# A change to a kernel

A Trainium2 kernel in raw Bass. Each change is traced through the code before it is run; then its result is given, and at the end why.

## The inputs

From the reference program:

~~~python
kernel_name = 'mk_flamingo_gated_d2_seqx_r4_d0dbe0'
~~~

The reference program's inputs, by name, type and shape:

~~~text
x: float32 [4, 512, 512]
ctx_512: float32 [4, 512, 128]
g_xattn: float32 [2]
g_ffn: float32 [2]
L0_ffn_w_gate: float32 [512, 8]
L0_ffn_w_gate_up: float32 [8, 512, 512]
L0_ffn_w_down: float32 [8, 256, 512]
L0_ffn_w_sh_gate_up: float32 [512, 2048]
L0_ffn_w_sh_down: float32 [1024, 512]
L1_ffn_gate_w: float32 [512, 32]
L1_ffn_wg: float32 [32, 512, 192]
L1_ffn_wu: float32 [32, 512, 192]
L1_ffn_wd: float32 [32, 192, 512]
L1_ffn_sg: float32 [512, 384]
L1_ffn_su: float32 [512, 384]
L1_ffn_sd: float32 [384, 512]
~~~

## The kernel

This version passes the check below. Parts that the changes do not touch are left out, as marked.

~~~python
from contextlib import ExitStack
import concourse.bass as bass
from concourse import mybir
ALU = mybir.AluOpType
ACT = mybir.ActivationFunctionType
AX = mybir.AxisListType
F32 = mybir.dt.float32
F32R = mybir.dt.float32r
I32 = mybir.dt.int32
P = 128
B, S, H = 4, 512, 512
TOK = B * S
TT = TOK // P
TPB = S // P
QH, KVH = 32, 8
D = H // QH
G = QH // KVH
KVD = KVH * D
EPS = 1e-5
UNITS = B * KVH
# ... lines 21 to 34 left out
RING_ORDER = [entry for k in range(KVH) for entry in ring_order(k)]
RING_BANK = {entry: i % 3 for i, entry in enumerate(RING_ORDER)}
RING_BANK[RING_ORDER[-1]] = 1
def make_attention(nc, layer, t):
    x = t["x"]
    with ExitStack() as ctx:
        def sb(name, shape, dt=F32):
            return ctx.enter_context(nc.sbuf_tensor(f"{name}_{layer}", shape, dt))
        def sem(name):
            return t["sem"]("attn_" + name)
        score_ps = ctx.enter_context(nc.psum_tensor(f"score_ps_{layer}", [P, 2, 2, S], F32))
        ring_ps = ctx.enter_context(nc.psum_tensor(f"ring_ps_{layer}", [P, 3, S], F32))
        out_ps = ctx.enter_context(nc.psum_tensor(f"out_ps_{layer}", [P, S], F32))
        xh = sb("xh", [P, TPB, 2, KVH, PAIR])
        ctx_tok = sb("ctx_tok", [P, TT, KVD])
        ctx_T = sb("ctx_T", [P, 2, TOK])
        k_hi, k_lo = sb("k_hi", [P, 2, TOK], F32R), sb("k_lo", [P, 2, TOK], F32R)
        v_ones = sb("v_ones", [P, RING, TPB, 32])
        stats, mean_var, rstd, minus_half = t["stats"], t["mean_var"], t["rstd"], t["minus_half"]
        gate_raw = sb("gate_raw", [P, 2])
        gate = t["gates"]
        q_raw = sb("q_raw", [P, 2, S])
        q_hi, q_lo = sb("q_hi", [P, 2, 2, S], F32R), sb("q_lo", [P, 2, 2, S], F32R)
        no_max = sb("no_max", [P // 4, 2, S])
        q_turned = sb("q_turned", [P, RING, 2, S], F32R)
        k_turned = sb("k_turned", [P, RING, S], F32R)
        maxima = sb("maxima", [P, 2, TPB, G])
        max_parts = sb("max_parts", [P, 2, TPB, 2 * G], F32R)
        max_rows = sb("max_rows", [2 * G, 2, S], F32R)
        probs = sb("probs", [P, 2, 2, 2, S])
# ... lines 65 to 76 stand in the diff
        max_placed = [sem("max_placed_even"), sem("max_placed_odd")]
# ... lines 78 to 87 stand in the diff
                step(B, k)
        def stage(b, k, lag):
            if isinstance(b, int) and not 0 <= b * KVH + k - lag < UNITS:
                return None
            return b * KVH + (k - lag)
        def batch_head(b, k, lag):
            return b + (k - lag) // KVH, (k - lag) % KVH
# ... lines 95 to 101 stand in the diff
            lag, n = LAG_MAX - (i + AHEAD) // SLOTS, (i + AHEAD) % SLOTS
            return lag, n, stage(b, k, lag)
        def ring(k, what, i=0):
            return ring_ps[:, RING_BANK[k, what, i], :]
# ... lines 106 to 126 stand in the diff
                    sp.nop(nofuse=True)
                if past(b, k, 2):
                    sp.wait_ge(placed[k % 2], b * (16 * PLACES * KVH // 2) + 16 * PLACES * (k // 2))
                    sp.nop(nofuse=True)
                half, rows = k // 4, slice((k % 4) * PAIR, (k % 4 + 1) * PAIR)
                for part, src in ((0, k_hi), (1, k_lo), (2, k_hi)):
# ... lines 133 to 139 stand in the diff
                                 ).then_inc(placed[k % 2], 16)
            def place_max(b, k):
                if (u := stage(b, k, LAG_NEG)) is None:
# ... lines 143 to 146 left out
                    sp.dma_start(q_turned[3 + 4 * part:P:64, slot, :, :].bitcast(F32),
                                 max_rows[part * G:(part + 1) * G, par, :].bitcast(F32)).then_inc(max_placed[par], 16)
            def step(b, k):
# ... lines 150 to 156 stand in the diff
            pool.memset(no_max[:], 0.0).then_inc(filled, 1)
            pool.memset(k_turned[:].bitcast(F32), -1.0).then_inc(filled, 1)
            pool.memset(v_ones[:], 0.0).then_inc(pool_set, 1)
# ... lines 160 to 162 left out
            def root(b, n=0):
                tiles = slice(b * TPB, (b + 1) * TPB)
                pool.wait_ge(ln_var, n + b + 1)
                pool.tensor_tensor(out=rstd[:, tiles], in0=mean_var[:, tiles, 1], in1=minus_half[:, tiles], op=ALU.pow
                                   ).then_inc(ln_rstd, 1)
            def put_v(b, k):
# ... lines 169 to 171 left out
                if past(b, k, LAG_MAX + RING):
                    pool.wait_ge(pv_done, TPB * u + (TPB - TPB * RING))
                    pool.nop(nofuse=True)
                pool.tensor_copy(v_ones[:, (k - LAG_MAX) % RING, :, 0:D], ctx_tok[:, bass.ds(bb * TPB, TPB), g * D:(g + 1) * D]
                                 ).then_inc(v_ready, 1)
            def split_max(b, k):
# ... lines 178 to 181 left out
                if past(b, k, LAG_NEG + 2):
                    pool.wait_ge(max_turned, u + (-1))
                pool.nop(nofuse=True)
                pool.tensor_copy(max_parts[:, par, :, 0:G], maxima[:, par, :, :]).then_inc(max_hi, 1)
                pool.wait_ge(max_hi, u + 1)
                pool.nop(nofuse=True)
                pool.tensor_tensor(out=max_parts[:, par, :, G:2 * G], in0=maxima[:, par, :, :],
                                   in1=max_parts[:, par, :, 0:G].bitcast(F32), op=ALU.subtract).then_inc(max_split, 1)
            def split_q(b, k):
                if (turn := turn_of(b, k)) is None:
                    return
                pair, half = (k + 3) // 2 % 2, (k + 3) // 4 % 2
                pool.wait_ge(q_copied, turn + 1)
                if past(b, k, 5):
                    for par in range(2):
                        pool.wait_ge(placed[par], b * (16 * PLACES * KVH // 2) + 32 * PLACES * ((k + 3) // 4 - 1))
# ... lines 198 to 204 stand in the diff
            def add_x(b, k):
                if (u := stage(b, k, LAG_OUT)) is None:
                    return
                bb, g = batch_head(b, k, LAG_OUT)
                xu = x[:, bass.ds(bb * TPB, TPB), g * (G * D):(g + 1) * (G * D)]
                pool.wait_ge(out_read, u + 1)
                pool.nop(nofuse=True)
                pool.tensor_tensor(out=xu, in0=xu, in1=scaled[:].rearrange("p (c h) d -> p c (h d)", c=TPB), op=ALU.add
# ... lines 213 to 225 stand in the diff
                put_v(b, k)
                split_q(b, k)
# ... lines 228 to 234 stand in the diff
            def ring_bank_free(b, k, what, i=0):
                at = RING_ORDER.index((k, what, i))
                for back in range(1, len(RING_ORDER)):
                    k0, what, i = RING_ORDER[at - back]
                    if RING_BANK[k0, what, i] != RING_BANK[RING_ORDER[at]]:
                        continue
                    b0, k0 = (b, k0) if back <= at else (b, k0 - KVH)
                    if isinstance(b0, int) and b0 * KVH + k0 < -KVH:
                        return
                    if what == "max":
                        _, n, u = max_place(b0, k0, i)
                        if u is not None:
                            return pe.wait_ge(max_taken, SLOTS * u + n + 1)
                    elif what == "neg":
                        if (u := stage(b0, k0, LAG_NEG)) is not None:
                            return pe.wait_ge(max_copied, u + 1)
# ... lines 251 to 257 stand in the diff
                    return
                pe.wait_ge(ln_done, b * TPB + (TPB if k < 4 else 2 * TPB))
# ... lines 260 to 264 left out
                mm.then_inc(q_turns, 1)
# ... lines 266 to 284 left out
            def score_for_max(b, k, i):
# ... lines 286 to 290 left out
                if n == 0:
                    pe.wait_ge(placed[par], 16 * PLACES * ((u + 2 - par) // 2) if isinstance(u, int) else
                               b * (16 * PLACES * KVH // 2) + 16 * PLACES * ((k - lag) // 2 + 1))
# ... lines 294 to 297 left out
            def score_for_exp(b, k, c, pair, a):
# ... lines 299 to 305 left out
                if a == 1 and (past(b, k, lag + 1) or n >= 2):
# ... lines 307 to 312 left out
            def probs_times_v(b, k, c):
                if (u := stage(b, k, LAG_EXP)) is None:
                    return
                if c == 0:
                    pe.wait_ge(v_ready, u + 1)
                    if past(b, k, LAG_EXP + 1):
# ... lines 319 to 326 left out
            def step(b, k):
                for d in range(SLOTS // 2):
                    c, pair = d // 2, d % 2
                    score_for_max(b, k, 2 * d)
                    score_for_exp(b, k, c + 1, pair, 1)
                    score_for_exp(b, k, c + 1, pair, 0)
                    score_for_max(b, k, 2 * d + 1)
                    if pair == 1:
                        probs_times_v(b, k, c)
                    if d == TURN_NEG_AT:
                        turn_max(b, k)
                    if d == TURN_Q_AT:
# ... lines 339 to 358 stand in the diff
                    return
                par = (k - LAG_NEG) % 2
                act.wait_ge(max_turned, u + 1)
                if past(b, k, LAG_NEG + 2):
                    act.wait_ge(max_placed[par], 16 * u + (0 if par == 0 else -16))
                act.activation(max_rows[:, par, :], ring(k, "neg")[0:2 * G, :], ACT.Copy).then_inc(max_copied, 1)
            def exp(b, k, c, pair):
# ... lines 366 to 368 left out
                if past(b, k, LAG_EXP + 1) or c >= 2:
# ... lines 370 to 372 left out
            def copy_out(b, k):
# ... lines 374 to 376 left out
                if past(b, k, LAG_OUT + 1):
                    act.wait_ge(out_turned, u + 0)
                act.activation(out_rows[:], out_ps[:], ACT.Copy).then_inc(out_copied, 1)
            def step(b, k):
                for n in range(2 * TPB):
                    exp(b, k, n // 2, n % 2)
                    if n == COPY_OUT_AT:
                        copy_out(b, k)
                    if n == COPY_NEG_AT:
# ... lines 386 to 402 stand in the diff
                dve.tensor_scalar(var, var, EPS, None, ALU.add).then_inc(ln_var, 1)
            def normalize(b, c):
                tile = slice(b * TPB + c, b * TPB + c + 1) if isinstance(b, int) else bass.ds(b * TPB + c, 1)
                dve.tensor_scalar(xh[:, c, :, :, :].rearrange("p a u e -> p u a e"),
# ... lines 407 to 431 stand in the diff
                    return
                par, c, h = (k - lag) % 2, n // G, n % G
                if n == 0 and past(b, k, lag + 2):
# ... lines 435 to 438 left out
            def scale_out(b, k):
# ... lines 440 to 445 left out
                if past(b, k, LAG_OUT + 1):
                    dve.wait_ge(x_added, u + 0)
# ... lines 448 to 467 stand in the diff
SOFT_SEMS = ("gathered_a", "gathered_b", "accumulated_a", "accumulated_b")
def make_ffn(nc, layer, t):
# ... lines 470 to 479 left out
    EVERY, DOWN = (4 * HC, 0) if layer == 0 else (3, TPB * FC)
# ... lines 481 to 484 left out
    with ExitStack() as ctx:
        def sb(name, shape, dt=F32):
            return ctx.enter_context(nc.sbuf_tensor(f"{name}_f{layer}", shape, dt))
        def sem(name):
            return t["sem"]("ffn_" + name)
        def soft_sem(name):
            return t["soft_sems"][layer][name]
        def dram(name, shape, dt=F32):
            return nc.dram_tensor(f"{name}_f{layer}", shape, dt, kind="Internal").ap()
        bank = ctx.enter_context(nc.psum_tensor(f"bank_f{layer}", [P, 8, 512], F32))
        xh_rows = dram("xh_rows", (ROWS, H))
        acc_rows = t["out"] if layer == 1 else dram("acc_rows", (ROWS, H))
        sched_dram = dram("sched_dram", (P, 3), I32)
        stats, mean_var, rstd, minus_half = t["stats"], t["mean_var"], t["rstd"], t["minus_half"]
        with ExitStack() as first_use:
            xh = first_use.enter_context(nc.sbuf_tensor(f"xh_f{layer}", [P, 2, TPB, H], F32))
        x_parts = sb("x_parts", [P, 2, HC, S], F32R)
        w_router = sb("w_router", [P, HC, E])
        logits_T = sb("logits_T", [E, S])
        logits = sb("logits", [P, TT, E])
        with ExitStack() as first_use:
            first_use.enter_context(nc.sbuf_tensor(f"w_gu_even_f{layer}", [P, HC, 2 * F], F32))
            slot_hot = first_use.enter_context(nc.sbuf_tensor(f"slot_hot_f{layer}", [P, HOTS, P], F32R))
            tile_hot = first_use.enter_context(nc.sbuf_tensor(f"tile_hot_f{layer}", [P, HOTS, 3, P], F32R))
# ... lines 509 to 527 left out
        ones_e, before, before_n = sb("ones_e", [P, E]), sb("before", [P, E]), sb("before_n", [P, E])
# ... lines 529 to 534 left out
        if layer == 1:
            w_sh_down = sb("w_sh_down", [P, FC, H])
        with ExitStack() as first_use:
            def sb_first(name, shape):
                return first_use.enter_context(nc.sbuf_tensor(f"{name}_f{layer}", shape, F32))
            w_sh_gate, w_sh_up = sb_first("w_sh_gate", [P, HC, FS]), sb_first("w_sh_up", [P, HC, FS])
            if layer == 0:
                w_sh_down = sb_first("w_sh_down", [P, FC, H])
            xT = sb_first("xT", [P, HC, TOK])
            silu_T, h_T = sb_first("silu_T", [P, NBK, S]), sb_first("h_T", [P, FC, S])
            w_sh_parts = first_use.enter_context(nc.sbuf_tensor(f"w_sh_parts_f{layer}", [P, 2, 2, HC, P], F32R))
# ... lines 546 to 549 left out
        ln_stats, ln_var, ln_rstd, ln_done = sem("ln_stats"), sem("ln_var"), sem("ln_rstd"), sem("ln_done")
        weights_in, spare_stored, const_set = (sem(n) for n in ("weights_in", "spare_stored", "const_set"))
        router_in = sem("router_in")
        xh_stored = [sem("xh_stored_even"), sem("xh_stored_odd")]
        xt_turned, xt_copied, lT_done, lT_copied, l_turned, logits_in = (sem(n) for n in
            ("xt_turned", "xt_copied", "lT_done", "lT_copied", "l_turned", "logits_in"))
        shifted, activated, chain = sem("shifted"), sem("activated"), sem("chain")
        mask_ready, ranked, ranks_read, y0_added = sem("mask_ready"), sem("ranked"), sem("ranks_read"), sem("y0_added")
        sched_ready, sched_out, sched_in = sem("sched_ready"), sem("sched_out"), sem("sched_in")
        places_ready, slot_hot_made, tile_hot_made, hot_used = (sem(n) for n in
            ("places_ready", "slot_hot_made", "tile_hot_made", "hot_used"))
        table_ready = sem("table_ready")
        gu_done, silu_done, h_done, y_done, y_read = (sem(n) for n in ("gu_done", "silu_done", "h_done", "y_done", "y_read"))
        acc_set, expert_w = sem("acc_set"), sem("expert_w")
        in_cols, gathered, xg_turned, xg_copied = sem("in_cols"), [soft_sem("gathered_a"), soft_sem("gathered_b")], sem("xg_turned"), sem("xg_copied")
        egu_done, esilu_done, eh_done, eh_turned, eh_copied, ey_done, ey_copied = (sem(n) for n in
            ("egu_done", "esilu_done", "eh_done", "eh_turned", "eh_copied", "ey_done", "ey_copied"))
        gu_hi_done, gu_split, dn_hi_done, dn_split, xg_hi, eh_hi = (sem(n) for n in
            ("gu_hi_done", "gu_split", "dn_hi_done", "dn_split", "xg_hi", "eh_hi"))
        sx_hi, sx_split, sw_hi, sw_split = sem("sx_hi"), sem("sx_split"), sem("sw_hi"), sem("sw_split")
        gate_done = sem("gate_done")
        out_cols = sem("out_cols")
# ... lines 572 to 577 left out
        def _(sp):
# ... lines 579 to 601 left out
            sp.dma_start(acc_rows[0:S, :].rearrange("(n p) d -> p n d", p=P), x[:, 0:TPB, :]).then_inc(acc_set, 16)
# ... lines 603 to 626 left out
        def _(pool):
            pool.wait_ge(ln_var, 1)
            pool.tensor_tensor(out=rstd[:, TT - TPB:TT], in0=mean_var[:, TT - TPB:TT, 1], in1=minus_half[:, TT - TPB:TT],
                               op=ALU.pow).then_inc(ln_rstd, 1)
# ... lines 631 to 697 left out
            def step(i, half, others=None):
                if others is None:
                    others = others_landed(i - 2)
                pool.wait_ge(xg_turned, i + 3)
                gather(i + 4, half)
                scatter(i - 2, half, others)
# ... lines 704 to 723 left out
        def _(pe):
# ... lines 725 to 871 left out
            def step(i, half):
                e_down, e_next = expert_of(i - 2), expert_of(i + 1)
                turn_h(i - 1, 1 - half)
                turn_x(i + 2, half)
                down(i - 2, half, e_down)
                gate_up(i + 1, 1 - half, e_next)
# ... lines 878 to 903 left out
        def _(act):
# ... lines 905 to 934 left out
            def shared_x_hi(g):
                act.wait_ge(gu_done, g * FC)
                act.activation(x_parts[:, 0, :, :], xT[:, :, g * S:(g + 1) * S], ACT.Copy).then_inc(sx_hi, 1)
# ... lines 938 to 1007 left out
            def step(i, half):
                late = split_of(i - 1)
                with act.If(late != 0):
                    gu_hi(late, 1)
                silu(i, half)
                h_hi(i - 1, 1 - half)
                x_hi(i + 2, half)
                e = split_of(i)
                with act.If(e != 0):
                    gu_hi(e, 0)
                y_out(i - 2, half)
                with act.If(late != 0):
                    dn_hi(late)
# ... lines 1021 to 1051 left out
        def _(dve):
            def normalize(i):
                if i >= 2 * TPB:
                    dve.wait_ge(xt_turned, i - 2 * TPB + 1)
                    dve.wait_ge(xh_stored[i // TPB % 2], 16 * (i // (2 * TPB)))
                if i == TT - TPB:
                    dve.wait_ge(ln_rstd, 1)
                dve.tensor_scalar(xh[:, (i // TPB) % 2, i % TPB, :], x[:, i, :], mean_var[:, i, 0:1], rstd[:, i:i + 1],
                                  ALU.subtract, ALU.mult).then_inc(ln_done, 1)
# ... lines 1061 to 1063 left out
            for i in last:
                dve.bn_stats(stats[:, i, :], x[:, i, :]).then_inc(ln_stats, 1)
            dve.wait_ge(ln_stats, TPB)
            for i in last:
                dve.bn_aggr(mean_var[:, i, :], stats[:, i, :]).then_inc(ln_stats, 1)
            dve.wait_ge(ln_stats, 2 * TPB)
# ... lines 1070 to 1084 left out
            if layer == 0:
                dve.wait_ge(logits_in, B)
                then(dve.tensor_reduce(stat1[:], logits[:], AX.X, ALU.max))
                dve.tensor_tensor(above[:], logits[:], over_e(stat1), ALU.subtract).then_inc(shifted, 1)
# ... lines 1089 to 1148 left out
            def experts_ended():
                then(dve.tensor_copy(ends_i[:], ends_f[:]))
                then(dve.tensor_scalar(before[:], ends_f[:], tile_f[:, 0:1], None, ALU.is_le))
                then(dve.tensor_tensor(before_n[:], before[:], tiles_f[:], ALU.mult))
                then(dve.tensor_reduce(ncol[:, 0:1], before[:], AX.X, ALU.add))
                then(dve.tensor_reduce(ncol[:, 1:2], before_n[:], AX.X, ALU.add))
            def next_expert():
                then(dve.tensor_scalar(next_e[:], ncol[:, 0:1], 1.0, None, ALU.add))
                then(dve.tensor_scalar(has_next[:], next_e[:], float(E), None, ALU.is_lt))
                then(dve.tensor_tensor(next_e[:], next_e[:], has_next[:], ALU.mult))
                then(dve.tensor_tensor(has_next[:], ncol[:, 1:2], tile_f[:], ALU.is_equal))
            def schedule_of():
                then(dve.tensor_tensor(sched_f[:, 1:2], next_e[:], has_next[:], ALU.mult))
                then(dve.tensor_scalar(sched_f[:, 0:1], ncol[:, 0:1], float(E - 1), None, ALU.min))
                then(dve.tensor_scalar(turns_i[:, 0:1], ends_i[:, E - 1:E], 1, None, ALU.logical_shift_right))
                then(dve.tensor_scalar(turns_i[:, 1:2], turns_i[:, 0:1], 2.0, -1.0, ALU.mult, ALU.add))
                then(dve.tensor_scalar(turns_i[:, 2:3], turns_i[:, 0:1], 2.0, -2.0, ALU.mult, ALU.add))
            def turn_counts():
                then(dve.tensor_scalar(turns_i[:, 3:4], turns_i[:, 0:1], -1.0, None, ALU.add))
                then(dve.tensor_scalar(turns_i[:, 3:4], turns_i[:, 3:4], 1, None, ALU.logical_shift_right))
                then(dve.tensor_scalar(turns_i[:, 4:5], turns_i[:, 0:1], 1, 1, ALU.bitwise_and, ALU.bitwise_xor))
                then(dve.tensor_scalar(turns_i[:, 5:6], turns_i[:, 0:1], 2.0, -4.0, ALU.mult, ALU.add))
            def last_tokens():
                then(dve.tensor_scalar(first_to[:], cum_t[:, :, TT - 1], float(P), None, ALU.min))
                then(dve.tensor_scalar(last_from[:], tiles_f[:], float(P), float(-P), ALU.mult, ALU.add))
                then(dve.tensor_tensor(total_t[:], cum_t[:], over_t(last_from), ALU.is_le))
                then(dve.tensor_reduce(last_from[:], total_t[:], AX.X, ALU.add))
            def first_tokens():
                then(dve.tensor_tensor(total_t[:], cum_t[:], over_t(first_to), ALU.is_lt))
                then(dve.tensor_scalar(meets[:], first_to[:], float(P), float(TT), ALU.is_lt, ALU.mult))
                then(dve.tensor_reduce(first_to[:], total_t[:], AX.X, ALU.add))
                then(dve.tensor_tensor(first_to[:], first_to[:], meets[:], ALU.add))
            def experts_meet():
                then(dve.tensor_tensor(meets[:, 0:E - 1], first_to[:, 1:E], last_from[:, 0:E - 1], ALU.is_ge))
                then(dve.tensor_copy(meets[:, E - 1:E], ones_e[:, 0:1]))
                then(dve.scalar_tensor_tensor(meets[:], ends_f[:], tile_f[:, 0:1], meets[:], ALU.is_equal, ALU.mult))
                then(dve.tensor_reduce(has_next[:], meets[:], AX.X, ALU.add))
            def landing_counts():
                then(dve.tensor_scalar(sched_i[:, 2:3], tile_f[:], 1.0, None, ALU.add))
                then(dve.tensor_scalar(sched_i[:, 2:3], sched_i[:, 2:3], 1, None, ALU.logical_shift_right))
                then(dve.scalar_tensor_tensor(next_e[:], sched_i[:, 2:3], -1.0, has_next[:], ALU.add, ALU.add))
                then(dve.tensor_scalar(sched_i[:, 2:3], next_e[:], 16.0, 16.0, ALU.mult, ALU.max))
                dve.tensor_copy(sched_i[:, 0:2], sched_f[:]).then_inc(sched_ready, 1)
            def tile_one_hot(n):
# ... lines 1193 to 1195 left out
                dve.scalar_tensor_tensor(tile_hot[:, n % HOTS, :, :], count_f[:, None, :].to_broadcast([P, 3, P]),
                                         tile_of[:, i, k:k + 1],
                                         entry[:, i, k, :, None].bitcast(F32).to_broadcast([P, 3, P]),
# ... lines 1199 to 1204 left out
            def shared_x_lo(g):
                dve.wait_ge(sx_hi, g)
                dve.tensor_tensor(x_parts[:, 1, :, :], xT[:, :, g * S:(g + 1) * S], x_parts[:, 0, :, :].bitcast(F32),
                                  ALU.subtract).then_inc(sx_split, 1)
            def shared_w_lo(n, o):
                f = n % FC
                dve.wait_ge(sw_hi, 2 * (n - FC) + o + 1)
                dve.tensor_tensor(w_sh_parts[:, o, 1, :, :], (w_sh_up if o else w_sh_gate)[:, :, f * P:(f + 1) * P],
                                  w_sh_parts[:, o, 0, :, :].bitcast(F32), ALU.subtract).then_inc(sw_split, 1)
# ... lines 1214 to 1216 left out
            def gu_lo(e, piece):
                dve.wait_ge(gu_hi_done, 2 * e + (piece + 1))
                par = e % 2 if isinstance(e, int) else dve.snap(e % 2)
                rows = slice(piece * HC // 2, (piece + 1) * HC // 2)
                parts = w_gu_parts[:, bass.ds(par, 1), :, rows, :].rearrange("p a s d f -> p (a s) (d f)")
                dve.tensor_tensor(parts[:, 1, :], w_gu[:, bass.ds(par, 1), rows, :].rearrange("p a d f -> p (a d f)"),
                                  parts[:, 0, :].bitcast(F32), ALU.subtract).then_inc(gu_split, 1)
            def finish_table():
                dve.wait_ge(hot_used, PAIRS)
                part = tmp[:].rearrange("p t e -> p (t e)")[:, 0:P]
                then(dve.scalar_tensor_tensor(part, bank[:, TABLE_BANK, 0:P], 0.5, spare_f[:].to_broadcast([P, P]),
# ... lines 1228 to 1242 left out
            for n in range(FC, B * FC):
# ... lines 1244 to 1265 left out
                for c in range(TPB):
# ... lines 1267 to 1270 left out
                    dve.wait_ge(y_done, TPB * g + c + 1)
                    if c == 0:
# ... lines 1273 to 1282 stand in the diff
                return dve.value_load(sched[0:1, bass.ds(i, 1), 1:2].rearrange("a i c -> a (i c)"), min_val=0, max_val=E - 1)
            def dn_lo(e):
                dve.wait_ge(dn_hi_done, e + 1)
                par = e % 2 if isinstance(e, int) else dve.snap(e % 2)
                parts = w_dn_parts[:, bass.ds(par, 1), :, :, :].rearrange("p a s f h -> p (a s) (f h)")
                dve.tensor_tensor(parts[:, 1, :], w_dn[:, bass.ds(par, 1), :, :].rearrange("p a f h -> p (a f h)"),
                                  parts[:, 0, :].bitcast(F32), ALU.subtract).then_inc(dn_split, 1)
            def x_lo(i, half):
                dve.wait_ge(xg_hi, i + 1)
                rows_in(i + 2, half)
                dve.tensor_tensor(xg_T[:, half, 1, :, :].rearrange("p d m -> p (d m)"), bank[:, 6, :],
                                  xg_T[:, half, 0, :, :].rearrange("p d m -> p (d m)").bitcast(F32), ALU.subtract
                                  ).then_inc(xg_copied, 1)
            def h_lo(i, half):
                dve.wait_ge(eh_hi, i + 1)
                dve.tensor_tensor(hg_T[:, half, 1, :, :].rearrange("p f m -> p (f m)"), bank[0:FW, 7, 0:FK * P],
                                  hg_T[:, half, 0, :, :].rearrange("p f m -> p (f m)").bitcast(F32), ALU.subtract
                                  ).then_inc(eh_copied, 1)
            def times_up(i, half):
                dve.wait_ge(esilu_done, i + 1)
                if not isinstance(i, int) or i >= 2:
                    dve.wait_ge(eh_turned, i + (-1))
                dve.tensor_tensor(h_tok[:, half, :], silu_g[:, half, :], bank[:, half, F:2 * F], ALU.mult).then_inc(eh_done, 1)
            def step(i, half):
                late = split_of(i - 1)
                with dve.If(late != 0):
                    gu_lo(late, 1)
                times_up(i, half)
                h_lo(i - 1, 1 - half)
                x_lo(i + 2, half)
                e = split_of(i)
                with dve.If(e != 0):
                    gu_lo(e, 0)
                with dve.If(late != 0):
                    dn_lo(late)
# ... lines 1318 to 1333 left out
            step(2, 0)
            with dve.Fori(1, turns) as turn:
                step(turn * 2 + 1, 1)
                step(turn * 2 + 2, 0)
            h_lo(turns * 2, 0)
    return acc_rows
INPUTS = ["x", "ctx_512", "g_xattn", "g_ffn",
          "L0_ffn_w_gate", "L0_ffn_w_gate_up", "L0_ffn_w_down", "L0_ffn_w_sh_gate_up", "L0_ffn_w_sh_down",
          "L1_ffn_gate_w", "L1_ffn_wg", "L1_ffn_wu", "L1_ffn_wd", "L1_ffn_sg", "L1_ffn_su", "L1_ffn_sd"]
def build_program(nc, arg, out):
    with ExitStack() as ctx:
        x = ctx.enter_context(nc.sbuf_tensor("x_res", [P, TT, H], F32))
        ident = ctx.enter_context(nc.sbuf_tensor("ident", [P, P], F32))
        ident_r = ctx.enter_context(nc.sbuf_tensor("ident_r", [P, P], F32R))
        gates = ctx.enter_context(nc.sbuf_tensor("gates", [P, 2], F32))
        stats = ctx.enter_context(nc.sbuf_tensor("stats", [P, TT, 6], F32))
        mean_var = ctx.enter_context(nc.sbuf_tensor("mean_var", [P, TT, 2], F32))
        rstd = ctx.enter_context(nc.sbuf_tensor("rstd", [P, TT], F32))
        minus_half = ctx.enter_context(nc.sbuf_tensor("minus_half", [P, TT], F32))
        ident_made = ctx.enter_context(nc.semaphore("ident_made"))
        soft_sems = [{name: ctx.enter_context(nc.semaphore(f"{name}_{layer}")) for name in SOFT_SEMS}
                     for layer in range(2)]
        sems = {}
        def sem(name):
            if name not in sems:
                sems[name] = ctx.enter_context(nc.semaphore(name))
            return sems[name]
# ... lines 1361 to 1371 left out
        shared = {"sem": sem, "soft_sems": soft_sems, "x": x, "ident": ident, "ident_r": ident_r, "gates": gates,
                  "stats": stats, "mean_var": mean_var, "rstd": rstd, "minus_half": minus_half,
                  "ctx": arg["ctx_512"], "ctx_T": arg["ctx_T"], "g_xattn": arg["g_xattn"], "g_ffn": arg["g_ffn"],
# ... lines 1375 to 1410 left out
~~~

## The check

Each version is built for the chip and then run in the instruction-level simulator with its race detector on. The run must end, and the outputs must be finite and agree with the reference within bounds. A version can fail by a data race, a semaphore race, a deadlock, NaN or inf, wrong values, a read of memory that it has not written, or a refusal by the build. The simulator fills memory that was never written with NaN and refuses most reads of bytes that still belong to an earlier tile.

## Change 1, to the kernel above

~~~diff
--- before.py
+++ after.py
@@ -65,12 +65,14 @@
         out_rows = sb("out_rows", [P, S])
         recip = sb("recip", [P, SLOTS])
         scaled = sb("scaled", [P, SLOTS, D])
-        ctx_loaded, ctx_T_loaded, gate_loaded = sem("ctx_loaded"), sem("ctx_T_loaded"), sem("gate_loaded")
-        x_loaded = [sem(f"x_loaded_{b}") for b in range(B)]
+        ctx_loaded, gate_loaded = sem("ctx_loaded"), sem("gate_loaded")
+        ctx_T_loaded = [sem(f"ctx_T_loaded_{b}") for b in range(B)]
+        x_first, x_loaded = [sem(f"x_first_{c}") for c in range(TPB)], [sem(f"x_loaded_{b}") for b in range(B)]
         ln_stats, ln_var, ln_rstd, ln_done = sem("ln_stats"), sem("ln_var"), sem("ln_rstd"), sem("ln_done")
         gate_ready, pool_set, filled = sem("gate_ready"), sem("pool_set"), sem("filled")
         k_hi_made, k_lo_made, v_gated, v_ready = sem("k_hi_made"), sem("k_lo_made"), sem("v_gated"), sem("v_ready")
         q_turns, q_copied, q_hi_made, q_split = sem("q_turns"), sem("q_copied"), sem("q_hi_made"), sem("q_split")
+        second_q = sem("second_q")
         placed = [sem("placed_even"), sem("placed_odd")]
         max_scored, max_taken = sem("max_scored"), sem("max_taken")
         max_hi, max_split, max_turned, max_copied = sem("max_hi"), sem("max_split"), sem("max_turned"), sem("max_copied")
@@ -78,10 +80,8 @@
         scored, exped, pv_done = sem("scored"), sem("exped"), sem("pv_done")
         out_copied, out_turned = sem("out_copied"), sem("out_turned")
         recip_ready, out_read, x_added = sem("recip_ready"), sem("out_read"), sem("x_added")
-        def steps(eng, step):
-            for k in range(KVH):
-                step(0, k)
-            with eng.Fori(1, B) as b:
+        def steps(step):
+            for b in range(B):
                 for k in range(KVH):
                     step(b, k)
             for k in range(LAG_OUT):
@@ -95,7 +95,7 @@
         def past(b, k, n):
             return not isinstance(b, int) or b * KVH + k >= n
         def turn_of(b, k):
-            if k % 2 == 0 or (isinstance(b, int) and b == B):
+            if k % 2 == 0 or b * KVH + k + 3 >= UNITS:
                 return None
             return b * (KVH // 2) + (k + 3) // 2
         def max_place(b, k, i):
@@ -106,21 +106,23 @@
         block = ctx.enter_context(nc.Block())
         @block.sync
         def _(sp):
+            def load_ctx_T(b):
+                sp.dma_start(ctx_T[:, :, b * S:(b + 1) * S], t["ctx_T"][:, :, b * S:(b + 1) * S]).then_inc(ctx_T_loaded[b], 16)
             def load_x(b):
                 sp.dma_start(x[:, b * TPB:(b + 1) * TPB, :],
                              t["x_rows"][b * S:(b + 1) * S, :].rearrange("(n p) d -> p n d", p=P)).then_inc(x_loaded[b], 16)
-            load_x(0)
-            sp.dma_start(ctx_T[:], t["ctx_T"]).then_inc(ctx_T_loaded, 16)
-            for i, g in enumerate((t["g_xattn"], t["g_ffn"])):
-                sp.dma_start(gate_raw[:, i:i + 1], g[layer:layer + 1].rearrange("(a n) -> a n", a=1).to_broadcast([P, 1])
-                             ).then_inc(gate_loaded, 16)
-            sp.dma_start(ctx_tok[:], t["ctx"].rearrange("b (n p) d -> p (b n) d", p=P)).then_inc(ctx_loaded, 16)
-            for b in range(1, B):
-                load_x(b)
+            for c in range(TPB):
+                sp.dma_start(x[:, c, :], t["x_rows"][c * P:(c + 1) * P, :]).then_inc(x_first[c], 16)
+            for b in range(B):
+                load_ctx_T(b)
+                if b == 0:
+                    sp.dma_start(ctx_tok[:], t["ctx"].rearrange("b (n p) d -> p (b n) d", p=P)).then_inc(ctx_loaded, 16)
+                else:
+                    load_x(b)
             def place(b, k):
                 if stage(b, k, 0) is None:
                     return
-                sp.wait_ge(k_lo_made, b + 1)
+                sp.wait_ge(k_lo_made, 2 * b + 2)
                 sp.nop(nofuse=True)
                 if past(b, k, RING):
                     sp.wait_ge(scored, b * (2 * TPB * KVH) + 2 * TPB * (k - RING + 1))
@@ -133,7 +135,10 @@
                     sp.dma_start(k_turned[part:P:4, k, :].bitcast(F32), src[rows, half, bass.ds(b * S, S)].bitcast(F32)
                                  ).then_inc(placed[k % 2], 16)
                 sp.dma_start(q_turned[3:P:4, k, :, :].bitcast(F32), no_max[:]).then_inc(placed[k % 2], 16)
-                sp.wait_ge(q_split, b * (KVH // 2) + (2 * (k // 4) + 2))
+                sp.wait_ge(q_split, b * (KVH // 2) + (2 * (k // 4) + 1))
+                sp.nop(nofuse=True)
+                if (b, k) == (0, 0):
+                    sp.wait_ge(second_q, 2)
                 sp.nop(nofuse=True)
                 for part, src in ((0, q_hi), (1, q_hi), (2, q_lo)):
                     sp.dma_start(q_turned[part:P:4, k, :, :].bitcast(F32), src[rows, half, :, :].bitcast(F32)
@@ -150,7 +155,7 @@
                 place(b, k)
                 place_max(b, k)
             sp.wait_ge(filled, 2)
-            steps(sp, step)
+            steps(step)
         @block.gpsimd
         def _(pool):
             pool.memset(minus_half[:], -0.5).then_inc(pool_set, 1)
@@ -198,7 +203,7 @@
                         pool.nop(nofuse=True)
                 pool.nop(nofuse=True)
                 pool.tensor_copy(q_hi[:, half, pair, :], q_raw[:, pair, :]).then_inc(q_hi_made, 1)
-                pool.wait_ge(q_hi_made, turn + 1)
+                pool.wait_ge(q_hi_made, max(1, turn))
                 pool.nop(nofuse=True)
                 pool.tensor_tensor(out=q_lo[:, half, pair, :], in0=q_raw[:, pair, :], in1=q_hi[:, half, pair, :].bitcast(F32),
                                    op=ALU.subtract).then_inc(q_split, 1)
@@ -213,13 +218,12 @@
                                    ).then_inc(x_added, 1)
             root(0)
             split_q(-1, 5)
-            split_q(-1, 7)
             pool.wait_ge(ctx_loaded, 16)
             pool.wait_ge(gate_ready, 1)
             pool.tensor_scalar(ctx_tok[:], ctx_tok[:], gate[:, 0:1], None, ALU.mult).then_inc(v_gated, 1)
             def step(b, k):
-                if isinstance(b, int) and b == 0 and 0 < k < B:
-                    root(k)
+                if k == 2 and b < B - 1:
+                    root(b + 1)
                 split_max(b, k)
                 if isinstance(b, int) and b == 0 and k == LAG_MAX:
                     pool.wait_ge(v_gated, 1)
@@ -228,7 +232,7 @@
                 add_x(b, k)
                 if isinstance(b, int) and b == B and k >= 1:
                     root(k - 1, B)
-            steps(pool, step)
+            steps(step)
         @block.tensor
         def _(pe):
             ident, ident_r = t["ident"], t["ident_r"]
@@ -251,7 +255,7 @@
                     elif what == "out":
                         if (u := stage(b0, k0, LAG_OUT)) is not None:
                             return pe.wait_ge(out_read, u + 1)
-                    elif not isinstance(b0, int) or -3 <= b0 * KVH + k0 < UNITS:
+                    elif -3 <= b0 * KVH + k0 < UNITS - 3:
                         return pe.wait_ge(q_copied, b0 * (KVH // 2) + (k0 + 3) // 2 + 1)
             def turn_q(b, k):
                 if (turn := turn_of(b, k)) is None:
@@ -339,20 +343,25 @@
                         turn_q(b, k)
                     if d == TURN_OUT_AT:
                         turn_out(b, k)
-            steps(pe, step)
+            steps(step)
         @block.scalar
         def _(act):
+            for i, g in enumerate((t["g_xattn"], t["g_ffn"])):
+                act.dma_start(gate_raw[:, i:i + 1], g[layer:layer + 1].rearrange("(a n) -> a n", a=1).to_broadcast([P, 1])
+                              ).then_inc(gate_loaded, 16)
             act.wait_ge(gate_loaded, 32)
             act.activation(gate[:], gate_raw[:], ACT.Tanh).then_inc(gate_ready, 1)
-            act.wait_ge(ctx_T_loaded, 16)
-            for b in range(B):
+            def round_k(b):
+                act.wait_ge(ctx_T_loaded[b], 16)
                 act.activation(k_hi[:, :, b * S:(b + 1) * S], ctx_T[:, :, b * S:(b + 1) * S], ACT.Copy).then_inc(k_hi_made, 1)
             def copy_q(b, k):
                 if (turn := turn_of(b, k)) is None:
                     return
                 act.wait_ge(q_turns, turn + 1)
-                if past(b, k, 1):
-                    act.wait_ge(q_split, turn + (-1))
+                if turn == 3:
+                    act.wait_ge(second_q, 2)
+                elif turn >= 2:
+                    act.wait_ge(q_split, max(1, turn - 2))
                 act.activation(q_raw[:, (k + 3) // 2 % 2, :], ring(k, "q"), ACT.Copy).then_inc(q_copied, 1)
             def copy_max(b, k):
                 if (u := stage(b, k, LAG_NEG)) is None:
@@ -386,17 +395,20 @@
                         copy_max(b, k)
                     if n == COPY_Q_AT:
                         copy_q(b, k)
+            round_k(0)
             copy_q(-1, 5)
             copy_q(-1, 7)
-            steps(act, step)
+            for b in range(1, B):
+                round_k(b)
+            steps(step)
         @block.vector
         def _(dve):
-            def moments(b, n=0):
-                tiles = range(b * TPB, (b + 1) * TPB)
-                for i in tiles:
-                    dve.bn_stats(stats[:, i, :], x[:, i, :]).then_inc(ln_stats, 1)
+            def moments_of_tile(b, c):
+                i = b * TPB + c
+                dve.bn_stats(stats[:, i, :], x[:, i, :]).then_inc(ln_stats, 1)
+            def moments_of_batch(b, n=0):
                 dve.wait_ge(ln_stats, 2 * TPB * (n + b) + TPB)
-                for i in tiles:
+                for i in range(b * TPB, (b + 1) * TPB):
                     dve.bn_aggr(mean_var[:, i, :], stats[:, i, :]).then_inc(ln_stats, 1)
                 dve.wait_ge(ln_stats, 2 * TPB * (n + b) + 2 * TPB)
                 var = mean_var[:, b * TPB:(b + 1) * TPB, 1]
@@ -407,25 +419,43 @@
                                   x[:, tile, :].rearrange("p t (u a e) -> p (t u) a e", u=KVH, a=2),
                                   mean_var[:, tile, 0:1].rearrange("p a o -> p (a o)"), rstd[:, tile],
                                   ALU.subtract, ALU.mult).then_inc(ln_done, 1)
-            def next_batch(b, n):
+            def next_batch(b, k, n):
                 c, rest = divmod(n, 4)
-                if rest:
-                    return
-                if c == 0:
-                    dve.wait_ge(ln_rstd, B)
-                    dve.wait_ge(q_turns, b * (KVH // 2) + KVH // 2)
-                normalize(b + 1 if isinstance(b, int) else (b + 1) % B, c)
-            def split_k(b):
+                if b + 1 >= B or rest:
+                    return
+                if k == 1:
+                    if c == 0:
+                        dve.wait_ge(x_loaded[b + 1], 16)
+                    moments_of_tile(b + 1, c)
+                elif k == 2 and c == 0:
+                    moments_of_batch(b + 1)
+                elif k == 3 and c < 2:
+                    split_k(b + 1, c)
+                elif k == KVH // 2:
+                    if c == 0:
+                        dve.wait_ge(ln_rstd, b + 2)
+                        dve.wait_ge(q_turns, b * (KVH // 2) + KVH // 2)
+                    normalize(b + 1, c)
+            def split_k(b, half):
                 dve.wait_ge(k_hi_made, b + 1)
                 cols = slice(b * S, (b + 1) * S)
-                dve.tensor_tensor(k_lo[:, :, cols], ctx_T[:, :, cols], k_hi[:, :, cols].bitcast(F32), ALU.subtract
+                dve.tensor_tensor(k_lo[:, half, cols], ctx_T[:, half, cols], k_hi[:, half, cols].bitcast(F32), ALU.subtract
                                   ).then_inc(k_lo_made, 1)
-            dve.wait_ge(x_loaded[0], 16)
-            moments(0)
+            def split_second_q():
+                dve.wait_ge(q_copied, 2)
+                dve.tensor_copy(q_hi[:, 0, 1, :], q_raw[:, 1, :]).then_inc(second_q, 1)
+                dve.wait_ge(second_q, 1)
+                dve.tensor_tensor(q_lo[:, 0, 1, :], q_raw[:, 1, :], q_hi[:, 0, 1, :].bitcast(F32), ALU.subtract).then_inc(second_q, 1)
+            for c in range(TPB):
+                dve.wait_ge(x_first[c], 16)
+                moments_of_tile(0, c)
+            moments_of_batch(0)
             dve.wait_ge(ln_rstd, 1)
             for c in range(TPB):
                 normalize(0, c)
-            split_k(0)
+            for half in range(2):
+                split_k(0, half)
+            split_second_q()
             def take_max(b, k, i):
                 lag, n, u = max_place(b, k, i)
                 if u is None:
@@ -448,20 +478,17 @@
                 dve.tensor_tensor(scaled[:], turned_out[:, :, 0:D],
                                   recip[:, :, None].to_broadcast([P, SLOTS, D]), ALU.mult).then_inc(out_read, 1)
             def step(b, k):
-                if isinstance(b, int) and b == 0 and 0 < k < B:
-                    dve.wait_ge(x_loaded[k], 16)
-                    moments(k)
-                    split_k(k)
-                if isinstance(b, int) and b == B and k >= 1:
+                if b == B and k >= 1:
                     dve.wait_ge(x_added, KVH * k)
-                    moments(k - 1, B)
+                    for c in range(TPB):
+                        moments_of_tile(k - 1, c)
+                    moments_of_batch(k - 1, B)
                 for n in range(SLOTS):
                     take_max(b, k, n)
                     if n == SCALE_AT:
                         scale_out(b, k)
-                    if k == KVH // 2:
-                        next_batch(b, n)
-            steps(dve, step)
+                    next_batch(b, k, n)
+            steps(step)
             dve.wait_ge(x_added, UNITS)
 SCHED = P + 8
 PRODUCTS = ((0, 0), (0, 1), (1, 0))
@@ -1273,10 +1300,22 @@
                         dve.wait_ge(y_read, TPB * g)
                     xc = x[:, g * TPB + c, :]
                     dve.scalar_tensor_tensor(xc, bank[:, 6 + c % 2, :], gate[:, 0:1], xc, ALU.mult, ALU.add).then_inc(y_read, 1)
-                    if g == 1:
-                        (experts_ended, next_expert, schedule_of, turn_counts)[c]()
-                    if g == 2:
-                        (last_tokens, first_tokens, experts_meet, landing_counts)[c]()
+                    if (g, c) == (1, 0):
+                        experts_ended()
+                    if (g, c) == (1, 1):
+                        next_expert()
+                    if (g, c) == (1, 2):
+                        schedule_of()
+                    if (g, c) == (1, 3):
+                        turn_counts()
+                    if (g, c) == (2, 0):
+                        last_tokens()
+                    if (g, c) == (2, 1):
+                        first_tokens()
+                    if (g, c) == (2, 2):
+                        experts_meet()
+                    if (g, c) == (2, 3):
+                        landing_counts()
                     if c + 1 == TPB and g + 1 < B:
                         tile_one_hots(used + DOWN + HOTS // 2)
             def split_of(i):
~~~

### Trace

1. The diff, hunk by hunk.
   - Semaphores: `ctx_T_loaded` becomes four, `x_first` adds four, and `second_q` is new.
   - `steps` unrolls `b`. `turn_of` stops at `b * KVH + k + 3 >= UNITS`.
   - SP: x batch 0 loads per tile and ctx_T per batch. `place` waits for `k_lo_made` 2b+2, a lower `q_split`, and `second_q` at (0,0).
   - Pool: the `q_hi_made` wait changes, `split_q(-1, 7)` is gone, and `root(b + 1)` moves to k == 2.
   - PE: the "q" condition in `ring_bank_free` changes.
   - ACT: gate DMAs are issued here, `round_k` is added, and `copy_q` waits are new.
   - DVE: moments, `k_lo` halves and normalisation are spread over steps k = 1..4. `split_second_q` is added.
   - FFN: indexed calls become an if chain.

2. Turn numbering. `turn_of(-1,5)` = 0, (-1,7) = 1, (0,1) = 2, (0,3) = 3, (0,5) = 4, (3,3) = 15. (3,5) gives 24+5+3 = 32 and None. There are 16 turns, two per four units, so 32 units are covered. The dropped turns read a wrapped batch that no unit used.

3. `q_split` and `q_hi_made` counts. Pool no longer makes turn 1, so both counts read 1 after turn 0, 2 after turn 2, and t after turn t.
   - `pool.wait_ge(q_hi_made, max(1, turn))` gives 1, 2, 3, ..., 15, exactly the count after its own copy.
   - `place(b, k)` waits for 4b + 2*(k//4) + 1. Half 0 of b = 1 needs turns 4 and 5: value 5. Half 1 of b = 3 needs turn 15: value 15, which is also the total, so it is reachable.
   - At b = 0, half 0 the value is 1, which covers turn 0 only. Is turn 1 covered? `sp.wait_ge(second_q, 2)` at (0,0) covers it, and places 1 to 3 follow in SP order.

4. Does `split_second_q` write the right place? Turn 1 has k = 7: `(k+3)//2 % 2` = 1 and `(k+3)//4 % 2` = 0. It reads `q_raw[:, 1]` and writes `q_hi[:, 0, 1]` and `q_lo[:, 0, 1]`, the pool's former target. The read follows `dve.wait_ge(q_copied, 2)`. The read of `q_hi` follows `dve.wait_ge(second_q, 1)`. The Trainium skill says, on the vector engine page, that the pipeline flush does not make a same-engine read-after-write safe; this wait does. SBUF operands from partition 0 are legal on DVE, which already writes F32R in `k_lo`.

5. Overwrites of these bytes. `q_raw[:, 1]` is next written by turn 3, which waits for `second_q` 2. Turn 2 writes `q_raw[:, 0]` after `q_split` max(1, 0) = 1, which is turn 0's subtract. Turn 4 waits for 2 (turn 2) and turn 5 waits for 3 (turn 3). A middle turn 9 waits for 7. `q_hi` half 0 is next written by pool turns 4 and 5, behind `placed[par]` at 32*PLACES, meaning units 0 to 3 are placed. SP had already waited for `second_q`.

6. Startup cycle? DVE normalises batch 0, does `split_k(0, half)` on `k_hi_made` 1, then waits for `q_copied` 2. ACT runs the gate, `round_k(0)`, `copy_q(-1,5)` and `copy_q(-1,7)`, the last two with no `q_split` wait. PE needs `ln_done` -4+8 = 4, already given, and at most `q_copied` 1 for a bank. PE's own prologue call lines are left out. Pool needs `ln_var` 1 and `q_copied` 1. No printed wait points back to DVE.

7. Loads. `x_first[c]` orders `moments_of_tile(0, c)`, and the row slice c*P..(c+1)*P matches the old "(n p)" layout. `x_loaded[b + 1]` is awaited at k == 1, n == 0. Each semaphore has one DMA, so no wait can be met by partial counts of two; `gate_loaded` has two and is awaited at the full 32. `ctx_T_loaded[b]` is awaited by ACT before `round_k(b)`, and DVE inherits it through `k_hi_made` b+1.

8. `k_lo`. Two increments per batch: `split_k(0, 0..1)` gives 2. Step (0,3) at n = 0 and 4 gives 4, and (2,3) gives 8. SP waits for 2b+2 = 2, 4, 6, 8. `place(1,0)` needs 4, made at DVE step (0,3), which needs nothing from SP's step (1,0).

9. Moments. `ln_stats`: batch 0 gives 8. At (0,1) four tiles give 12, and `moments_of_batch(1)` waits for 8+4 = 12, then 16. Batch 3 ends at 32. At b = B, k = 1 the wait is 8*4+4 = 36 after four more. `root(b + 1)` waits for `ln_var` b+2 and makes `ln_rstd` b+2, which `next_batch` awaits at k == 4. For b = 2 all three are 4.

10. Can `root(b + 1)` at pool step (b,2) deadlock? It precedes `split_max(b,2)`, while DVE makes `ln_var` after `take_max(b, 2, 0)`. That take needs PE's first score of step (b,2), issued before anything else of that step. PE's step (b,1) needs pool work of step 1 or earlier, such as `split_max`, `put_v`, `add_x`. `scale_out(b,1)` needs `x_added` u, which is pool step (b,0). The exact waits inside `take_max` and `score_for_max` and the LAG constants are left out. A reuse wait on `maxima` would concern the unit two back, normally split a step earlier. No printed line closes a cycle.

11. `xh`. `normalize(1, 0)` at (0,4) waits for `q_turns` 4, so turns 0 to 3 have read batch 0. PE turn 4 at (0,5) waits for `ln_done` 8. The last turn, (3,3), waits for 16, and 4*4 = 16 are made.

12. `ring_bank_free`. A "q" entry exists for -3 <= 8*b0+k0 < 29, the complement of the None rule. At (3,5) the position is 29, so the loop goes on to the bank's earlier user and waits on that instead. At 27 the wait is 12+3+1 = 16, the `q_copied` total. This closes both a hang and a PSUM conflict.

13. End phase: `x_added` KVH*k, `moments_of_batch(k - 1, B)` and `root(k - 1, B)` keep their counts. `rstd` is rewritten only after `ln_var`, which DVE raises after its last normalise. The gate DMAs from ACT are plain HWDGE copies, which the Trainium skill's DMA page allows on that engine. Seven or eight more semaphores should fit the 256 on the core, of which some are reserved, by the printed names. The FFN chain calls the same eight functions at the same (g, c).

14. Weighing. No fault was found. The riskiest new access is SP's read of `q_hi[:, 0, 1]` and `q_lo[:, 0, 1]` for the first places, now written by DVE; `sp.wait_ge(second_q, 2)` closes it. The remaining doubt is the moved `root` wait against left-out lines. The forecast is a pass.

Verdict before the run: it passes the check (chance of passing: 88 in 100).

### Result

The version passed the check. It also gave the right result on a Trainium2 chip.

## Why change 1 passed

A near version failed with a semaphore race:

~~~text
SemaphoreRace: DVE (I-5324) increments semaphore 136:attn_q_hi_made from 1 to 2 and is not ordered after Pool (I-661)'s wait for it >= 1, which can be met by Pool (I-659) (incremented it to 1) and also by this update: on hardware the wait may pass after either.
~~~

From that version to this one (the hunks that bear on the fault; 3 others are left out):

~~~diff
--- before.py
+++ after.py
@@ -73,4 +73,5 @@
         k_hi_made, k_lo_made, v_gated, v_ready = sem("k_hi_made"), sem("k_lo_made"), sem("v_gated"), sem("v_ready")
         q_turns, q_copied, q_hi_made, q_split = sem("q_turns"), sem("q_copied"), sem("q_hi_made"), sem("q_split")
+        second_q = sem("second_q")
         placed = [sem("placed_even"), sem("placed_odd")]
         max_scored, max_taken = sem("max_scored"), sem("max_taken")
@@ -135,5 +136,8 @@
                                  ).then_inc(placed[k % 2], 16)
                 sp.dma_start(q_turned[3:P:4, k, :, :].bitcast(F32), no_max[:]).then_inc(placed[k % 2], 16)
-                sp.wait_ge(q_split, b * (KVH // 2) + (2 * (k // 4) + 2))
+                sp.wait_ge(q_split, b * (KVH // 2) + (2 * (k // 4) + 1))
+                sp.nop(nofuse=True)
+                if (b, k) == (0, 0):
+                    sp.wait_ge(second_q, 2)
                 sp.nop(nofuse=True)
                 for part, src in ((0, q_hi), (1, q_hi), (2, q_lo)):
@@ -202,5 +204,5 @@
                 pool.nop(nofuse=True)
                 pool.tensor_copy(q_hi[:, half, pair, :], q_raw[:, pair, :]).then_inc(q_hi_made, 1)
-                pool.wait_ge(q_hi_made, turn + 1)
+                pool.wait_ge(q_hi_made, max(1, turn))
                 pool.nop(nofuse=True)
                 pool.tensor_tensor(out=q_lo[:, half, pair, :], in0=q_raw[:, pair, :], in1=q_hi[:, half, pair, :].bitcast(F32),
@@ -357,6 +359,8 @@
                     return
                 act.wait_ge(q_turns, turn + 1)
-                if past(b, k, 1):
-                    act.wait_ge(q_split, turn + (-1))
+                if turn == 3:
+                    act.wait_ge(second_q, 2)
+                elif turn >= 2:
+                    act.wait_ge(q_split, max(1, turn - 2))
                 act.activation(q_raw[:, (k + 3) // 2 % 2, :], ring(k, "q"), ACT.Copy).then_inc(q_copied, 1)
             def copy_max(b, k):
@@ -440,7 +444,7 @@
             def split_second_q():
                 dve.wait_ge(q_copied, 2)
-                dve.tensor_copy(q_hi[:, 0, 1, :], q_raw[:, 1, :]).then_inc(q_hi_made, 1)
-                dve.wait_ge(q_hi_made, 2)
-                dve.tensor_tensor(q_lo[:, 0, 1, :], q_raw[:, 1, :], q_hi[:, 0, 1, :].bitcast(F32), ALU.subtract).then_inc(q_split, 1)
+                dve.tensor_copy(q_hi[:, 0, 1, :], q_raw[:, 1, :]).then_inc(second_q, 1)
+                dve.wait_ge(second_q, 1)
+                dve.tensor_tensor(q_lo[:, 0, 1, :], q_raw[:, 1, :], q_hi[:, 0, 1, :].bitcast(F32), ALU.subtract).then_inc(second_q, 1)
             for c in range(TPB):
                 dve.wait_ge(x_first[c], 16)
~~~

The fragile place is the second q turn, whose split now runs on DVE while Pool splits the other turns. Any increment that a wait on a count does not stand for, but that could also meet it, must be ordered after the wait or after the increments it does stand for.

In the near version DVE's copy ended in `.then_inc(q_hi_made, 1)`, the semaphore on which Pool waits for its own copy. The message names Pool's wait for `>= 1`, which Pool's I-659 can meet and DVE's I-5324 also. Had DVE come first, Pool could subtract `q_hi[:, half, pair, :]` before its own copy had landed. DVE's copy stood behind `ln_rstd` 1, `k_hi_made` 1 and `q_copied` 2, none of which Pool raises after its copy or its wait, so nothing ordered DVE's increment after either.

Here DVE counts on `second_q` alone: copy to 1, `dve.wait_ge(second_q, 1)`, subtract to 2. The printed lines leave `q_hi_made` and `q_split` to Pool, whose wait `max(1, turn)` equals its own count. The first reader of the second turn's split and the overwriter of its `q_raw` both wait on it: `sp.wait_ge(second_q, 2)` before the first places, and `act.wait_ge(second_q, 2)` before turn 3 overwrites `q_raw[:, 1]`.

The deciding rule, that no unordered increment may also meet a wait, comes from the message. The DVE self-wait is needed because, by the Trainium skill's vector engine page, the pipeline flush does not protect a same-engine read-after-write.

The trace in hindsight. The forecast was right. Steps 3 to 5 decided it: Pool's counts run 1, 2, 3 up to 15, and `second_q` 2 guards both SP's read and the turn 3 overwrite. They never say why DVE may not share `q_hi_made`, the danger that the near run shows. Step 13's "Seven or eight" is exactly 8: three for `ctx_T_loaded`, four for `x_first`, one for `second_q`. Step 10 rested on left-out waits in `score_for_max` and `take_max` and on the unseen LAG constants; step 6 rested on PE's left-out prologue. The finished run settles both doubts about deadlock, and the absence of a race report settles the `q_hi` handover in the simulator.

To carry over. When one item of a counted series moves to another engine, check each wait on the old counter for an unordered increment that could also meet it. Where the item gets its own semaphore, recount the old waits and find every reader and overwriter of that item's buffers.
